# A change to a kernel

A Trainium2 kernel in raw Bass. Each change is traced through the code before it is run; then its result is given, and at the end why.

## The inputs

From the reference program:

~~~python
kernel_name = 'mk_gnn_resnorm_d2_gnn_r8_2baa54'
~~~

The reference program's inputs, by name, type and shape:

~~~text
x: float32 [12500, 128]
src: int32 [412500]
dst: int32 [412500]
edge_attr_4: float32 [412500, 4]
edge_attr_64: float32 [412500, 64]
node_vec1: float32 [12500, 1]
L0_gnn_W1: float32 [128, 128]
L0_gnn_b1: float32 [128]
L0_gnn_W2: float32 [128, 128]
L0_gnn_b2: float32 [128]
L1_gnn_W_sc0: float32 [32, 32]
L1_gnn_W_sc1: float32 [32, 32]
L1_gnn_W_l1_0: float32 [32, 32]
L1_gnn_W_l1_1: float32 [32, 32]
L1_gnn_W_fc1: float32 [64, 64]
L1_gnn_W_fc2: float32 [64, 128]
L1_gnn_W_l2_A0: float32 [32, 32]
L1_gnn_W_l2_B0: float32 [32, 32]
L1_gnn_W_l2_C1: float32 [32, 32]
L1_gnn_W_l2_D1: float32 [32, 32]
L1_gnn_W_l3_A: float32 [32, 1]
L1_gnn_W_l3_B: float32 [32, 1]
~~~

## The kernel

This version passes the check below. Parts that the changes do not touch are left out, as marked.

~~~python
from contextlib import ExitStack
import numpy as np
import concourse.bass as bass
from concourse import mybir
from concourse.alu_op_type import AluOpType as ALU
ACT = mybir.ActivationFunctionType
AX = mybir.AxisListType
F32 = mybir.dt.float32
BF16 = mybir.dt.bfloat16
I32 = mybir.dt.int32
I16 = mybir.dt.int16
F16 = mybir.dt.float16
P = 128
N = 12500
E = 412500
D = 128
MUL = 32
ES = 64
NB = -(-N // P)
TAIL = N - (NB - 1) * P
T = 8
GE = P * T
# ... lines 23 to 28 stand in the diff
PEELED = 8
AHEAD = 4
assert PEELED % AHEAD == 0 and NQ % AHEAD == 0
EPS = 1e-5
HI = NB
WIN = 5
# ... lines 35 to 78 left out
    full = [P] * QB
# ... lines 80 to 85 left out
def staged_steps(engine, stages, slots=2):
# ... lines 87 to 107 left out
def later(g, n):
    return not isinstance(g, int) or g >= n
def worked_out(engine, reg, value):
    if isinstance(value, int):
        return value
    engine.reg_mov(reg, value)
    return reg
class Bounds:
    def __init__(self, engine, name, c):
        self.engine, self.c = engine, c
# ... lines 118 to 120 left out
    def load_next(self, g, slot):
        if slot % 2 == 1 and (not isinstance(g, int) or g + 1 < NG):
            self.load(g + 1, (slot // 2 + 1) % 2)
# ... lines 124 to 129 left out
        def sb(name, shape, dt=F32):
            return ctx.enter_context(nc.sbuf_tensor(name, shape, dt))
        def sem(name):
            c.past_semaphores.append(ctx.enter_context(nc.semaphore(name)))
            return c.past_semaphores[-1]
# ... lines 135 to 148 left out
        self.loaded = sem("weights_loaded")
        self.iotas = sem("iotas_made")
        self.cleared = sem("weights_cleared")
# ... lines 152 to 224 left out
class BoundsTable:
    def __init__(self, nc, ctx, c, dst_groups, bounds_dram, base_dram):
        self.nc = nc
        self.c, self.dst_groups, self.bounds_dram, self.base_dram = c, dst_groups, bounds_dram, base_dram
        def sb(name, shape, dt=F32):
            return ctx.enter_context(nc.sbuf_tensor(name, shape, dt))
        def sem(name):
            c.past_semaphores.append(ctx.enter_context(nc.semaphore(name)))
            return c.past_semaphores[-1]
# ... lines 234 to 241 stand in the diff
        self.step = sem("bt_step")
        self.moved = sem("bt_moved")
        self.counts = [min(P, NG - P * i) for i in range(TC)]
    def load(self, sp):
        for i, n in enumerate(self.counts):
# ... lines 247 to 253 stand in the diff
        sp.wait_ge(self.moved, 32)
        sp.dma_start(c.bounds[:], self.bounds_dram.rearrange("(a g) e -> a (g e)", a=1)).then_inc(self.moved, 16)
        sp.dma_start(c.base[:], self.base_dram.partition_broadcast(P)).then_inc(self.moved, 16)
        sp.wait_ge(self.moved, 64)
    def work_out(self, dve):
        dve.memset(self.least[:], 0)
        dve.memset(self.most[:], 0).then_inc(self.step, 1)
        dve.wait_ge(self.step, 1)
        dve.wait_ge(self.landed, 16 * TC)
        for i, n in enumerate(self.counts):
            dve.tensor_reduce(self.least[0:n, i:i + 1], self.dst[0:n, i, :], AX.X, ALU.min)
# ... lines 265 to 277 stand in the diff
        def sem(n):
            c.past_semaphores.append(ctx.enter_context(nc.semaphore("w_" + n)))
            return c.past_semaphores[-1]
        near_landed, staged_landed = c.near_landed, c.staged_landed
        consts = Constants(nc, ctx, c, w)
        bounds = BoundsTable(nc, ctx, c, dst_groups, bounds_dram, base_dram)
        def sb(n, shape, dt=F32):
            return ctx.enter_context(nc.sbuf_tensor("w_" + n, shape, dt))
# ... lines 286 to 296 left out
        past = sb("past", [P, 4, WP], BF16)
# ... lines 298 to 310 left out
        rel = sb("rel", [P, 2, EW], BF16)
# ... lines 312 to 324 left out
        turned = [ctx.enter_context(nc.psum_tensor(f"w_turned{i}", [P, 2, 2, P], F32)) for i in range(2)]
        landed, iotas, made, past_ready, past_used, quad_ready, rows_ready = [
            sem(n) for n in ("landed", "iotas", "made", "past_ready", "past_used", "quad_ready", "rows_ready")]
        taken, chain, split, turned_ready, kept, degree_ready, total_ready, all_ready, stored = [
            sem(n) for n in ("taken", "chain", "split", "turned_ready", "kept", "degree_ready", "total_ready",
                             "all_ready", "stored")]
        vec_cleared, vec_landed, vec_ready = [sem(n) for n in ("vec_cleared", "vec_landed", "vec_ready")]
        LINKS = 4
# ... lines 333 to 477 left out
        def sb(n, shape, dt=F32):
            return ctx.enter_context(nc.sbuf_tensor("a_" + n, shape, dt))
        def sem(n):
            c.past_semaphores.append(ctx.enter_context(nc.semaphore("a_" + n)))
            return c.past_semaphores[-1]
# ... lines 483 to 485 left out
        ident = sb("ident", [P, P], BF16)
# ... lines 487 to 489 left out
        sums = ctx.enter_context(nc.psum_tensor("a_sums", [P, 2 * PAIRS, 512], F32))
        over_d = ctx.enter_context(nc.psum_tensor("a_over_d", [P, 2, 512], F32))
        iotas, tables, hot_ready, hot_used, pair_kept, pair_summed = [
            sem(n) for n in ("iotas", "tables", "hot_ready", "hot_used", "pair_kept", "pair_summed")]
        stored = [sem(f"stored{i}") for i in range(2)]
        pairs = BWIN // 2
        both = 2 * WIN
# ... lines 497 to 576 left out
        def sb(n, shape, dt=F32):
            return ctx.enter_context(nc.sbuf_tensor("s_" + n, shape, dt))
        def sem(n):
            return ctx.enter_context(nc.semaphore("s_" + n))
        ends = sb("ends", [P, 2 * T], I32)
# ... lines 582 to 589 left out
        least = sb("least", [P, 2, HI])
        root = sb("root", [P, 2, HI])
        rows = sb("rows", [NB, P])
        counts = ctx.enter_context(nc.psum_tensor("s_counts", [P, 2, 512], F32))
        turned = ctx.enter_context(nc.psum_tensor("s_turned", [P, 512], F32))
        ends_landed, chain, hot_ready, counts_ready, group_past, done, root_ready, turned_ready, landed = [
            sem(n) for n in ("ends_landed", "chain", "hot_ready", "counts_ready", "group_past", "done", "root_ready",
                             "turned_ready", "landed")]
        LINKS = 3
# ... lines 599 to 606 left out
                with groups(sp, "sp") as g:
# ... lines 608 to 663 left out
def convolve_counts(nc, c, name, table, a_dram, acc, scaled=None):
    ctx = ExitStack()
    with ctx:
        def sb(n, shape, dt=F32):
            return ctx.enter_context(nc.sbuf_tensor(f"{name}_{n}", shape, dt))
        def sem(n):
            return ctx.enter_context(nc.semaphore(f"{name}_{n}"))
# ... lines 671 to 674 left out
        sums = [ctx.enter_context(nc.psum_tensor(f"{name}_sums{i}", [P, 2, BLK], F32)) for i in range(2)]
# ... lines 676 to 678 left out
        cleared, ready, part0, rest_ready, part1, parts_ready, a_used, sums_kept = [
            sem(n) for n in ("cleared", "ready", "part0", "rest_ready", "part1", "parts_ready", "a_used", "sums_kept")]
        flat = acc[:].rearrange("p b n -> p (b n)")
# ... lines 682 to 691 left out
        with nc.Block() as block:
# ... lines 693 to 776 left out
            def _(pe):
                for s in range(NSPAN):
                    if s >= 2:
                        pe.wait_ge(sums_kept, s - 1)
                    for i in range(NHC):
# ... lines 782 to 790 left out
                        mm.then_inc(a_used, 1)
def convolve_rest(nc, c, name, table, edges, acc):
    ctx = ExitStack()
    with ctx:
        def sb(n, shape, dt=F32):
            return ctx.enter_context(nc.sbuf_tensor(f"{name}_{n}", shape, dt))
        def sem(n):
            return ctx.enter_context(nc.semaphore(f"{name}_{n}"))
        ends = sb("ends", [P, 2 * T], I32)
# ... lines 800 to 806 stand in the diff
                             "group_past")]
        def groups(engine, label):
            count = engine.alloc_register(f"{name}_{label}_groups")
            engine.load(count, c.slow_groups[0:1, 0:1])
            return engine.Fori(0, count)
        with nc.Block() as block:
            @block.sync
            def _(sp):
                with groups(sp, "sp") as g:
                    sp.wait_ge(group_past, sp.snap(g + 1))
                    sp.dma_start(ends[:], edges[bass.ds(g, 1)].rearrange("a p e -> p (a e)")).then_inc(ends_landed, 16)
            @block.gpsimd
            def _(pool):
                landed_reg = pool.alloc_register(f"{name}_pool_landed")
                with groups(pool, "pool") as g:
# ... lines 822 to 824 left out
                    for t in range(T):
# ... lines 826 to 828 left out
                        ).then_inc(rows_landed, 16)
            @block.vector
            def _(dve):
                dve.sem_inc(group_past, 1)
                visits = dve.alloc_register(f"{name}_dve_visits")
                rels = dve.alloc_register(f"{name}_dve_rels")
                first, past = [dve.alloc_register(f"{name}_dve_{n}") for n in ("first", "past")]
                dve.reg_mov(visits, 0)
                dve.reg_mov(rels, 0)
                with groups(dve, "dve") as g:
                    dve.wait_ge(ends_landed, dve.snap(g * 16 + 16))
                    dve.tensor_scalar(rel[:], ends[:, T:2 * T], c.base[:, bass.ds(g, 1)], c.ok_far[:, 0:1],
# ... lines 841 to 856 stand in the diff
            @block.tensor
            def _(pe):
                visits = pe.alloc_register(f"{name}_pe_visits")
                first, past = [pe.alloc_register(f"{name}_pe_{n}") for n in ("first", "past")]
                pe.reg_mov(visits, 1)
# ... lines 862 to 872 stand in the diff
    ctx = ExitStack()
    with ctx:
        agg = ctx.enter_context(nc.sbuf_tensor("n1_agg", [P, 2, QB, P], F32))
        bias = ctx.enter_context(nc.sbuf_tensor("n1_bias", [P, 2, QB, D], F32))
        out = ctx.enter_context(nc.sbuf_tensor("n1_out", [P, 2, QB, D], F32))
        prod = [ctx.enter_context(nc.psum_tensor(f"n1_prod{b}", [P, QB, D], F32)) for b in range(2)]
# ... lines 879 to 937 left out
        sb = lambda n, shape: ctx.enter_context(nc.sbuf_tensor(name + n, shape, F32))
# ... lines 939 to 944 left out
        self.reg = nc.vector.alloc_register(name + "stats_due")
# ... lines 946 to 989 left out
def second_nodes(nc, c, x, acc, x1_dram, table, skip_dram):
    ctx = ExitStack()
    with ctx:
        def sb(n, shape):
            return ctx.enter_context(nc.sbuf_tensor("n2_" + n, shape, F32))
        def sem(n):
            return ctx.enter_context(nc.semaphore("n2_" + n))
        agg = sb("agg", [P, 2, QB, P])
# ... lines 998 to 1005 left out
        turned = ctx.enter_context(nc.psum_tensor("n2_turned", [P, QB, P], F32))
        both = [ctx.enter_context(nc.psum_tensor(f"n2_both{b}", [P, QB, 2 * D], F32)) for b in range(2)]
        agg_ready, prod_ready, xb_ready, y_ready, x1_ready, turned_ready, x1t_ready, both_ready, feat_ready, tail = [
            sem(n) for n in ("agg_ready", "prod_ready", "xb_ready", "y_ready", "x1_ready", "turned_ready",
                             "x1t_ready", "both_ready", "feat_ready", "tail")]
        s.semaphores(sem)
        landed = [sem(f"landed{i}") for i in range(AHEAD)]
        x1_stored = [sem(f"x1_stored{i}") for i in range(2)]
        feat_stored = [sem(f"feat_stored{i}") for i in range(2)]
        with nc.Block() as block:
# ... lines 1016 to 1045 left out
                def turn(i, b, blocks):
                    act.wait_ge(turned_ready, i + 1)
                    if later(i, 2):
                        act.wait_ge(both_ready, i - 1)
                    act.activation(x1t[:, b, 0:len(blocks)], turned[:, 0:len(blocks)], ACT.Copy
                                   ).then_inc(x1t_ready, 1)
# ... lines 1052 to 1070 left out
                def turn(i, b, blocks):
                    pe.wait_ge(x1_ready, i + 1)
                    if later(i, 1):
                        pe.wait_ge(x1t_ready, i)
                    for j, n in enumerate(blocks):
                        mm = pe.transpose(turned[:, j, 0:n], x1[0:n, b, j], c.ident[0:n, 0:n])
                    mm.then_inc(turned_ready, 1)
# ... lines 1078 to 1105 left out
            def _(dve):
                dve.memset(turned[:], 0.0)
                s.clear(dve)
                def residual(i, b, blocks):
# ... lines 1110 to 1117 left out
                    last.then_inc(y_ready, 1)
# ... lines 1119 to 1121 left out
                def normalise(i, b, blocks):
                    s.invert_root(dve, i, b, blocks)
                    if later(i, 2):
                        dve.wait_ge(turned_ready, i - 1)
# ... lines 1126 to 1132 stand in the diff
            return ctx.enter_context(nc.sbuf_tensor("t_" + n, shape, dt))
        def ps(n, shape=(P, 512)):
# ... lines 1135 to 1383 stand in the diff
            return ctx.enter_context(nc.sbuf_tensor("n3_" + n, shape, F32))
        def sem(n):
            return ctx.enter_context(nc.semaphore("n3_" + n))
        W = D + 1
        agg = sb("agg", [P, 2, 2, QB, P])
# ... lines 1389 to 1404 left out
        landed = [sem(f"landed{i}") for i in range(AHEAD)]
        stored = [sem(f"stored{i}") for i in range(2)]
        with nc.Block() as block:
            @block.sync
            def _(sp):
                def load(i, slot, blocks):
                    if later(i, AHEAD):
                        sp.wait_ge(mix_ready, i - (AHEAD - 1))
                    for dst, src in ((x1, x1_dram), (skip, skip_dram)):
                        for p, sl, rows in rows_of(src, i, blocks):
                            sp.dma_start(dst[p, slot, sl], rows).then_inc(tail if blocks[-1] < P else landed[slot], 16)
                def store(i, slot, blocks):
                    b = slot % 2
                    sp.wait_ge(out_ready, i + 1)
                    for p, sl, rows in rows_of(out_dram, i, blocks):
                        sp.dma_start(rows, out[p, b, sl]).then_inc(stored[b], 16)
# ... lines 1421 to 1424 left out
            def _(act):
                def stage_sums(i, b, blocks):
# ... lines 1427 to 1434 stand in the diff
                act.activation(cos[:], cos_arg[:], ACT.Sin).then_inc(trig_ready, 1)
                act.activation(sin[:], sin_arg[:], ACT.Sin).then_inc(trig_ready, 1)
# ... lines 1437 to 1470 left out
            def _(pe):
                def body(i, b, blocks):
# ... lines 1473 to 1479 left out
                    mm.then_inc(conv_ready, 1)
                node_steps(pe, body)
            @block.vector
            def _(dve):
                dve.memset(raw[:], 0.0)
                s.clear(dve)
                def keep(i, b, blocks):
                    dve.wait_ge(conv_ready, i + 1)
                    pairs = [(j, 2, P) for j in range(0, QB, 2)] if blocks[-1] == P else [
# ... lines 1489 to 1495 stand in the diff
                dve.wait_ge(conv_kept, NQ + 1)
                def link(n, ins):
                    ins.then_inc(angles, 1)
                    dve.wait_ge(angles, n)
                link(1, dve.tensor_tensor(angle[:], raw[:], c.node_vec[:], ALU.mult))
# ... lines 1501 to 1510 left out
                def residual(i, slot, blocks):
                    b = slot % 2
                    dve.wait_ge(mix_ready, i + 1)
                    if later(i, AHEAD):
# ... lines 1515 to 1521 stand in the diff
                    dve.wait_ge(y_ready, i + 1)
                    s.statistics(dve, y[:, slot], i, b, blocks)
                def normalise(i, slot, blocks):
                    if later(i, 2):
# ... lines 1526 to 1532 stand in the diff
    base_dram = dram("base_dram", [TC * P])
    degree_dram = dram("degree_dram", [WG * P * WIN])
    table_0, table_1, table_2 = (dram(f"table_{i}", [N, D]) for i in range(3))
    x1_dram = dram("x1_dram", [N, D])
    skip_dram = dram("skip_dram", [N, D])
# ... lines 1538 to 1541 left out
    with ctx:
        def sb(name, shape, dt=F32):
            return ctx.enter_context(nc.sbuf_tensor(name, shape, dt))
# ... lines 1545 to 1548 left out
        c.iota = sb("c_iota", [P, P])
        c.ident = sb("c_ident", [P, P])
# ... lines 1551 to 1555 left out
        c.w_fc1 = sb("c_w_fc1", [2 * ES, 2 * ES])
        c.w_fc2 = sb("c_w_fc2", [2 * ES, 2 * P])
        c.bounds = sb("c_bounds", [1, TC * P * 2], I32)
        c.base = sb("c_base", [P, TC * P])
        c.node_vec = sb("c_node_vec", [P, NB])
# ... lines 1561 to 1563 left out
        with nc.sbuf_tensor("lo_pair", [P, WG * P, 2, 2], BF16) as lo_pair, \
                nc.sbuf_tensor("key_t", [P, 2, WG * P], F32) as key_t:
# ... lines 1566 to 1569 left out
        with nc.sbuf_tensor("acc_0", [D, NB + 1, P], F32) as acc:
            convolve_counts(nc, c, "c1", x, a_dram, acc, table_0)
            convolve_rest(nc, c, "r1", table_0, edges, acc)
            first_nodes(nc, c, acc, table_1)
# ... lines 1574 to 1583 stand in the diff
def kernel(**inputs):
    import concourse.bacc as bacc
    from concourse.bass_utils import run_bass_kernel_spmd
    src, dst = np.asarray(inputs["src"]), np.asarray(inputs["dst"])
    full = (NG - 1) * GE
    repeated = full - (E - GE)
    src_groups = np.concatenate([src[:full], src[E - GE:]]).reshape(NG, P, T)
# ... lines 1591 to 1596 stand in the diff
    edge_rows = np.concatenate([src_rows, dst_rows], axis=1)
    marks = dst_rows[:, ROW - 1].reshape(RT, MARKS)
    nc = bacc.Bacc("TRN2", target_bir_lowering=False, num_devices=1)
    arrays = {}
    def given(name, a):
        a = np.ascontiguousarray(a)
        arrays[f"in_{name}"] = a
        return nc.dram_tensor(f"in_{name}", a.shape, mybir.dt.from_np(a.dtype), kind="ExternalInput").ap()
    x = given("x", inputs["x"])
    edges_d = given("edges", edges)
# ... lines 1607 to 1617 stand in the diff
~~~

## The check

Each version is built for the chip and then run in the instruction-level simulator with its race detector on. The run must end, and the outputs must be finite and agree with the reference within bounds. A version can fail by a data race, a semaphore race, a deadlock, NaN or inf, wrong values, a read of memory that it has not written, or a refusal by the build. The simulator fills memory that was never written with NaN and refuses most reads of bytes that still belong to an earlier tile.

## Change 1, to the kernel above

~~~diff
--- before.py
+++ after.py
@@ -23,6 +23,9 @@
 NG = -(-E // GE)
 SLOTS = 8
 FAR = 1 << 14
+WIDE = 64
+HID = T // 2 * P
+PACK = HID + T * 4 + 2 * T
 TC = -(-NG // P)
 QB = 4
 NQ = (NB - 1) // QB
@@ -234,8 +237,6 @@
         self.dst = sb("bt_dst", [P, TC, GE], I32)
         self.least = sb("bt_least", [P, TC], I32)
         self.most = sb("bt_most", [P, TC], I32)
-        self.most_in = sb("bt_most_in", [P, TC], I32)
-        self.most_block = sb("bt_most_block", [P, TC], I32)
         self.bounds = sb("bt_bounds", [P, TC, 2], I32)
         self.base = sb("bt_base", [P, TC])
         self.landed = sem("bt_landed")
@@ -247,7 +248,7 @@
             sp.dma_start(self.dst[0:n, i, :], self.dst_groups[P * i:P * i + n, :]).then_inc(self.landed, 16)
     def store(self, sp):
         c = self.c
-        sp.wait_ge(self.step, 7)
+        sp.wait_ge(self.step, 5)
         with self.nc.allow_non_contiguous_dma(reason="a table of a few numbers per partition"):
             sp.dma_start(self.bounds_dram.rearrange("(c p) e -> p c e", p=P), self.bounds[:]).then_inc(self.moved, 16)
             sp.dma_start(self.base_dram.rearrange("(c p) -> p c", p=P), self.base[:]).then_inc(self.moved, 16)
@@ -265,13 +266,9 @@
             last = dve.tensor_reduce(self.most[0:n, i:i + 1], self.dst[0:n, i, :], AX.X, ALU.max)
         last.then_inc(self.step, 1)
         dve.wait_ge(self.step, 2)
-        dve.tensor_scalar(self.most_in[:], self.most[:], float(NB * P - 1), None, ALU.min).then_inc(self.step, 1)
-        dve.tensor_scalar(self.bounds[:, :, 0], self.least[:], 7, None, ALU.arith_shift_right).then_inc(self.step, 1)
-        dve.wait_ge(self.step, 4)
-        dve.tensor_scalar(self.most_block[:], self.most_in[:], 7, None, ALU.arith_shift_right).then_inc(self.step, 1)
-        dve.wait_ge(self.step, 5)
-        dve.tensor_scalar(self.bounds[:, :, 1], self.most_block[:], 1.0, None, ALU.add).then_inc(self.step, 1)
-        dve.tensor_scalar(self.base[:], self.bounds[:, :, 0], float(P), None, ALU.mult).then_inc(self.step, 1)
+        dve.tensor_scalar(self.bounds[:, :, 1], self.most[:], float(N - 1), 1.0, ALU.min, ALU.add).then_inc(self.step, 1)
+        dve.tensor_copy(self.bounds[:, :, 0], self.least[:]).then_inc(self.step, 1)
+        dve.tensor_copy(self.base[:], self.least[:]).then_inc(self.step, 1)
 def find_windows(nc, c, w, edge_rows, marks, dst_groups, node_vec, bounds_dram, base_dram, degree_dram, lo_pair, key_t):
     ctx = ExitStack()
     with ctx:
@@ -800,7 +797,8 @@
         rows = sb("rows", [P, T, D])
         near = sb("near", [P, T])
         rel = sb("rel", [P, T])
-        hot = sb("hot", [P, T, P])
+        hot = sb("hot", [P, T, WIDE])
+        flat = acc[:].rearrange("p b n -> p (b n)")
         sums = ctx.enter_context(nc.psum_tensor(f"{name}_sums", [P, 512], F32))
         ends_landed, rows_landed, rel_ready, hot_ready, sums_ready, sums_added, group_past = [
             sem(n) for n in ("ends_landed", "rows_landed", "rel_ready", "hot_ready", "sums_ready", "sums_added",
@@ -841,16 +839,17 @@
                                       ALU.subtract, ALU.add).then_inc(rel_ready, 1)
                     dve.reg_add(rels, rels, 1)
                     dve.load([first, past], c.bounds[0:1, bass.ds(g * 2, 2)])
-                    with dve.Fori(first, past) as blk:
+                    with dve.Fori(first, past, WIDE) as node:
+                        at = dve.snap(node, min_val=0, max_val=N - 1)
                         dve.wait_ge(rel_ready, rels)
-                        dve.tensor_tensor(hot[:], c.iota[:, None, 0:P].to_broadcast([P, T, P]),
-                                          rel[:, :, None].to_broadcast([P, T, P]), ALU.is_equal).then_inc(hot_ready, 1)
+                        dve.tensor_tensor(hot[:], c.iota[:, None, 0:WIDE].to_broadcast([P, T, WIDE]),
+                                          rel[:, :, None].to_broadcast([P, T, WIDE]), ALU.is_equal).then_inc(hot_ready, 1)
                         dve.reg_add(visits, visits, 1)
                         dve.wait_ge(hot_ready, visits)
-                        dve.tensor_scalar(rel[:], rel[:], float(-P), None, ALU.add).then_inc(rel_ready, 1)
+                        dve.tensor_scalar(rel[:], rel[:], float(-WIDE), None, ALU.add).then_inc(rel_ready, 1)
                         dve.reg_add(rels, rels, 1)
                         dve.wait_ge(sums_ready, visits)
-                        dve.tensor_tensor(acc[:, blk, :], acc[:, blk, :], sums[:, 0:P], ALU.add
+                        dve.tensor_tensor(flat[:, bass.ds(at, WIDE)], flat[:, bass.ds(at, WIDE)], sums[:, 0:WIDE], ALU.add
                                           ).then_inc(sums_added, 1)
                         dve.wait_ge(sums_added, visits)
                     dve.sem_inc(group_past, 1)
@@ -862,11 +861,11 @@
                 with groups(pe, "pe") as g:
                     rows_due = pe.snap(g * (16 * T) + 16 * T)
                     pe.load([first, past], c.bounds[0:1, bass.ds(g * 2, 2)])
-                    with pe.Fori(first, past):
+                    with pe.Fori(first, past, WIDE):
                         pe.wait_ge(rows_landed, rows_due)
                         pe.wait_ge(hot_ready, visits)
                         for t in range(T):
-                            mm = pe.matmul(sums[:, 0:P], rows[:, t, :], hot[:, t, :], start=t == 0, stop=t == T - 1)
+                            mm = pe.matmul(sums[:, 0:WIDE], rows[:, t, :], hot[:, t, :], start=t == 0, stop=t == T - 1)
                         mm.then_inc(sums_ready, 1)
                         pe.reg_add(visits, visits, 1)
 def first_nodes(nc, c, acc, table):
@@ -1126,7 +1125,7 @@
                         dve.wait_ge(x1_stored[b], (i - b) * 8)
                     s.apply(dve, y[:, b], x1[:, b], i, b, blocks).then_inc(x1_ready, 1)
                 staged_steps(dve, [residual, normalise])
-def product_edges(nc, c, table, edges, attr, scalars, acc_ad, acc_bc):
+def product_edges(nc, c, table, packed, acc):
     ctx = ExitStack()
     with ctx:
         def sb(n, shape, dt=F32):
@@ -1135,249 +1134,195 @@
             return ctx.enter_context(nc.psum_tensor("t_" + n, list(shape), F32))
         def sem(n):
             return ctx.enter_context(nc.semaphore("t_" + n))
-        ends = sb("ends", [P, SLOTS, 2 * T], I32)
-        attrs = sb("attrs", [P, SLOTS, T, 4])
-        scal = sb("scal", [P, SLOTS, T * ES])
+        group = sb("group", [P, SLOTS, PACK])
         rows = sb("rows", [P, SLOTS, T, D])
-        scal_t = sb("scal_t", [P, T // 2 * P])
-        hidden = sb("hidden", [P, T // 2 * P])
+        hidden = sb("hidden", [P, HID])
         ad = sb("ad", [P, 2, T, 2 * MUL])
         cg = sb("cg", [P, T, MUL])
         ge = sb("ge", [P, T, 3, MUL])
         dot = sb("dot", [P, T, MUL])
-        dot3 = sb("dot3", [P, T, MUL])
         msg_ad = sb("msg_ad", [P, 2, T, D])
         msg_bc = sb("msg_bc", [P, 2, T, D])
         rel = sb("rel", [P, T])
-        hot = sb("hot", [P, 2, T, P])
-        sums = ps("sums", (P, 2, 512))
-        turned = ps("turned")
-        layer1 = ps("layer1")
+        hot = sb("hot", [P, T, WIDE])
+        sums = ps("sums", (P, 4, P))
+        layer1 = [ps(f"layer1{i}") for i in range(2)]
         weight = [ps(f"weight{i}", (P, T, 4 * MUL)) for i in range(2)]
         loaded = [sem(f"loaded{i}") for i in range(SLOTS)]
         rows_landed = [sem(f"rows_landed{i}") for i in range(SLOTS)]
-        groups_past, cleared, rel_ready, hot_ready, sums_ready, sums_added = [
-            sem(n) for n in ("groups_past", "cleared", "rel_ready", "hot_ready", "sums_ready", "sums_added")]
-        turned_ready, scal_t_ready, layer1_ready, hidden_ready, weight_ready, msg_ready, chain_sem = [
-            sem(n) for n in ("turned_ready", "scal_t_ready", "layer1_ready", "hidden_ready", "weight_ready",
-                             "msg_ready", "chain")]
-        ad_ready = sem("ad_ready")
+        layer1_ready, hidden_ready, weight_ready, ad_ready, ge_ready, cg_ready, dot_ready, msg_ready = [
+            sem(n) for n in ("layer1_ready", "hidden_ready", "weight_ready", "ad_ready", "ge_ready", "cg_ready",
+                             "dot_ready", "msg_ready")]
+        rel_set, rel_ready, hot_ready, sums_ready, sums_added = [
+            sem(n) for n in ("rel_set", "rel_ready", "hot_ready", "sums_ready", "sums_added")]
+        flat = acc[:].rearrange("p h b n -> p h (b n)")
+        def ends_of(slot):
+            return group[:, slot, HID + 4 * T:PACK].bitcast(I32)
+        def attrs_of(slot):
+            return group[:, slot, HID:HID + 4 * T].rearrange("p (t k) -> p t k", k=4)
+        def in_range(g):
+            return not isinstance(g, int) or g < NG
         with nc.Block() as block:
             @block.sync
             def _(sp):
-                past_reg, landed_reg = sp.alloc_register("t_sp_past"), sp.alloc_register("t_sp_landed")
+                past = sp.alloc_register("t_sp_past")
+                sp.reg_mov(past, 0)
                 def body(g, slot, r):
-                    at = g * GE if not isinstance(g, int) else min(g * GE, E - GE)
                     if later(g, SLOTS):
-                        past = worked_out(sp, past_reg, g - (SLOTS - 1))
-                        landed = worked_out(sp, landed_reg, r * (16 * T))
-                        sp.wait_ge(turned_ready, past)
-                    sp.dma_start(scal[:, slot], scalars[bass.ds(at, GE), :].rearrange("(p t) e -> p (t e)", t=T)
-                                 ).then_inc(loaded[slot], 16)
-                    if later(g, SLOTS):
-                        sp.wait_ge(groups_past, past)
-                        sp.wait_ge(rows_landed[slot], landed)
-                    sp.dma_start(ends[:, slot, :], edges[bass.ds(g, 1)].rearrange("a p e -> p (a e)")
-                                 ).then_inc(loaded[slot], 16)
-                    if later(g, SLOTS):
+                        sp.reg_add(past, past, 1)
                         sp.wait_ge(msg_ready, past)
-                    sp.dma_start(attrs[:, slot].rearrange("p t k -> p (t k)"),
-                                 attr[bass.ds(at, GE), :].rearrange("(p t) e -> p (t e)", t=T)
+                    sp.dma_start(group[:, slot, :], packed[bass.ds(g, 1)].rearrange("a p e -> p (a e)")
                                  ).then_inc(loaded[slot], 16)
                 split_groups(sp, body)
             @block.gpsimd
             def _(pool):
-                landed_reg, past_reg = pool.alloc_register("t_pool_landed"), pool.alloc_register("t_pool_past")
+                landed, past = pool.alloc_register("t_pool_landed"), pool.alloc_register("t_pool_past")
+                pool.reg_mov(landed, 0)
+                pool.reg_mov(past, 0)
                 def body(g, slot, r):
-                    landed = worked_out(pool, landed_reg, r * 48 + 48)
-                    past = worked_out(pool, past_reg, g - (SLOTS - 1))
-                    pool.wait_ge(loaded[0], 48)
+                    if slot == 0:
+                        pool.reg_add(landed, landed, 16)
+                    pool.wait_ge(loaded[0], 16)
                     pool.wait_ge(loaded[slot], landed)
                     if later(g, SLOTS):
+                        pool.reg_add(past, past, 1)
                         pool.wait_ge(msg_ready, past)
                     for t in range(T):
                         pool.indirect_dma_start(
                             out=rows[:, slot, t, :], out_offset=None, in_=table,
-                            in_offset=bass.IndirectOffsetOnAxis(ap=ends[:, slot, t:t + 1], axis=0),
+                            in_offset=bass.IndirectOffsetOnAxis(ap=ends_of(slot)[:, t:t + 1], axis=0),
                         ).then_inc(rows_landed[slot], 16)
                 split_groups(pool, body)
             @block.scalar
             def _(act):
-                def turn(g):
-                    act.wait_ge(turned_ready, g + 1)
-                    if later(g, 1):
-                        act.wait_ge(layer1_ready, g)
-                    act.activation(scal_t[:], turned[:], ACT.Copy).then_inc(scal_t_ready, 1)
-                def hide(g):
-                    act.wait_ge(layer1_ready, g + 1)
-                    if later(g, 1):
-                        act.wait_ge(weight_ready, g)
-                    act.activation(hidden[:], layer1[:], ACT.Silu, scale=0.125).then_inc(hidden_ready, 1)
-                def scale_ad(g, slot, r):
-                    act.wait_ge(loaded[slot], r * 48 + 48)
-                    if later(g, 2):
-                        act.wait_ge(msg_ready, g - 1)
-                    act.wait_ge(weight_ready, g + 1)
+                now = act.alloc_register("t_act_now")
+                act.reg_mov(now, 1)
+                def hide(slot):
+                    act.wait_ge(layer1_ready, now)
+                    act.activation(hidden[:], layer1[slot % 2][:], ACT.Silu, scale=0.125).then_inc(hidden_ready, 1)
+                def scale_ad(slot):
+                    act.wait_ge(weight_ready, now)
                     for t in range(T):
                         mul = act.activation(ad[:, slot % 2, t], weight[slot % 2][:, t, 0:2 * MUL], ACT.Copy,
-                                             scale=attrs[:, slot, t, 0:1])
+                                             scale=attrs_of(slot)[:, t, 0:1])
                     mul.then_inc(ad_ready, 1)
-                turn(0)
                 hide(0)
-                turn(1)
-                scale_ad(0, 0, 0)
+                scale_ad(0)
+                act.reg_add(now, now, 1)
                 hide(1)
                 def body(g, slot, r):
-                    if not isinstance(g, int) or g + 2 < NG:
-                        turn(g + 2)
-                    if not isinstance(g, int) or g + 1 < NG:
-                        scale_ad(g + 1, (slot + 1) % SLOTS, r + (slot + 1) // SLOTS)
-                    if not isinstance(g, int) or g + 2 < NG:
-                        hide(g + 2)
+                    if in_range(g + 1):
+                        scale_ad((slot + 1) % SLOTS)
+                    if in_range(g + 2):
+                        act.reg_add(now, now, 1)
+                        hide(slot)
                 split_groups(act, body)
             @block.tensor
             def _(pe):
-                visits = pe.alloc_register("t_pe_visits")
+                now, landed, visits = [pe.alloc_register(f"t_pe_{n}") for n in ("now", "landed", "visits")]
                 bounds = Bounds(pe, "t_pe_bound", c)
                 bounds.load(0, 0)
-                side = pe.alloc_register("t_pe_side")
-                pe.reg_mov(visits, 1)
-                pe.reg_mov(side, 0)
-                def turn(g, slot, r):
-                    pe.wait_ge(loaded[slot], r * 48 + 48)
-                    if later(g, 1):
-                        pe.wait_ge(scal_t_ready, g)
-                    for j in range(T // 2):
-                        mm = pe.transpose(turned[:, j * P:(j + 1) * P], scal[:, slot, j * P:(j + 1) * P],
-                                          c.ident[:])
-                    mm.then_inc(turned_ready, 1)
-                def layer_1(g):
-                    pe.wait_ge(scal_t_ready, g + 1)
-                    if later(g, 1):
-                        pe.wait_ge(hidden_ready, g)
-                    pe.matmul(layer1[:], c.w_fc1[:], scal_t[:], start=True, stop=True).then_inc(layer1_ready, 1)
-                def layer_2(g, b):
-                    pe.wait_ge(hidden_ready, g + 1)
-                    if later(g, 2):
-                        pe.wait_ge(msg_ready, g - 1)
+                pe.reg_mov(now, 1)
+                pe.reg_mov(landed, 16)
+                pe.reg_mov(visits, 0)
+                def layer_1(slot):
+                    pe.wait_ge(loaded[slot], landed)
+                    pe.matmul(layer1[slot % 2][:], c.w_fc1[:], group[:, slot, 0:HID], start=True, stop=True
+                              ).then_inc(layer1_ready, 1)
+                def layer_2(b):
+                    pe.wait_ge(hidden_ready, now)
                     for j in range(T // 2):
                         mm = pe.matmul(weight[b][:, 2 * j:2 * j + 2, :], hidden[:, j * P:(j + 1) * P],
                                        c.w_fc2[:], start=True, stop=True)
                     mm.then_inc(weight_ready, 1)
-                turn(0, 0, 0)
                 layer_1(0)
-                turn(1, 1, 0)
-                layer_2(0, 0)
                 layer_1(1)
+                layer_2(0)
                 def body(g, slot, r):
                     first, past = bounds.of(slot)
-                    if not isinstance(g, int) or g + 2 < NG:
-                        turn(g + 2, (slot + 2) % SLOTS, r + (slot + 2) // SLOTS)
-                    if not isinstance(g, int) or g + 1 < NG:
-                        layer_2(g + 1, (slot + 1) % 2)
+                    if in_range(g + 1):
+                        pe.reg_add(now, now, 1)
+                        layer_2((slot + 1) % 2)
                     bounds.load_next(g, slot)
-                    if not isinstance(g, int) or g + 2 < NG:
-                        layer_1(g + 2)
-                    msg_due = pe.snap(g + 1)
-                    with pe.Fori(first, past):
-                        of = pe.snap(side, min_val=0, max_val=1)
-                        pe.wait_ge(msg_ready, msg_due)
+                    if in_range(g + 2):
+                        if (slot + 2) % SLOTS == 0:
+                            pe.reg_add(landed, landed, 16)
+                        layer_1((slot + 2) % SLOTS)
+                    with pe.Fori(first, past, WIDE):
+                        pe.reg_add(visits, visits, 1)
                         pe.wait_ge(hot_ready, visits)
-                        for t in range(T):
-                            pe.matmul(sums[:, of, 0:P], msg_ad[:, slot % 2, t, :], hot[:, of, t, :],
-                                      start=t == 0, stop=t == T - 1)
-                        for t in range(T):
-                            mm = pe.matmul(sums[:, of, P:2 * P], msg_bc[:, slot % 2, t, :], hot[:, of, t, :],
-                                           start=t == 0, stop=t == T - 1)
+                        for h, msg in enumerate((msg_ad, msg_bc)):
+                            for t in range(T):
+                                mm = pe.matmul(sums[:, 0, h * WIDE:(h + 1) * WIDE], msg[:, slot % 2, t, :],
+                                               hot[:, t, :], start=t == 0, stop=t == T - 1)
                         mm.then_inc(sums_ready, 1)
-                        pe.reg_mod(side, visits, 2)
-                        pe.reg_add(visits, visits, 1)
                 split_groups(pe, body)
             @block.vector
             def _(dve):
-                dve.memset(acc_ad[:], 0.0)
-                dve.memset(acc_bc[:], 0.0)
-                dve.memset(sums[:], 0.0).then_inc(cleared, 1)
-                dve.wait_ge(cleared, 1)
-                visits = dve.alloc_register("t_dve_visits")
-                rels = dve.alloc_register("t_dve_rels")
-                before = dve.alloc_register("t_dve_before")
-                side = dve.alloc_register("t_dve_side")
-                side_before = dve.alloc_register("t_dve_side_before")
+                dve.memset(acc[:, 0], 0.0)
+                dve.memset(acc[:, 1], 0.0)
+                dve.memset(sums[:], 0.0).then_inc(sums_ready, 1)
+                now, landed, visits, before = [dve.alloc_register(f"t_dve_{n}")
+                                               for n in ("now", "landed", "visits", "before")]
                 bounds = Bounds(dve, "t_dve_bound", c)
                 bounds.load(0, 0)
-                dve.reg_mov(visits, 0)
-                dve.reg_mov(rels, 0)
-                dve.reg_mov(before, NB)
-                dve.reg_mov(side, 0)
-                dve.reg_mov(side_before, 1)
-                LINKS = 5
+                for reg in (now, landed, visits, before):
+                    dve.reg_mov(reg, 0)
                 def add_sums():
-                    at = dve.snap(before, min_val=0, max_val=NB)
-                    of = dve.snap(side_before, min_val=0, max_val=1)
+                    at = dve.snap(before, min_val=0, max_val=N - 1)
+                    both = sums[:, 0, :].rearrange("p (h n) -> p h n", h=2)
                     dve.wait_ge(sums_ready, visits)
-                    dve.wait_ge(sums_added, visits)
-                    dve.tensor_tensor(acc_ad[:, at, :], acc_ad[:, at, :], sums[:, of, 0:P], ALU.add)
-                    dve.tensor_tensor(acc_bc[:, at, :], acc_bc[:, at, :], sums[:, of, P:2 * P], ALU.add
+                    dve.tensor_tensor(flat[:, :, bass.ds(at, WIDE)], flat[:, :, bass.ds(at, WIDE)], both, ALU.add
                                       ).then_inc(sums_added, 1)
-                def messages(g, slot, r):
+                def messages(slot):
                     b = slot % 2
                     w = weight[b]
-                    e0 = attrs[:, slot, :, 0:1]
-                    e1 = attrs[:, slot, :, 1:4]
+                    e1 = attrs_of(slot)[:, :, 1:4]
                     g0 = rows[:, slot, :, 0:MUL]
                     g1 = rows[:, slot, :, MUL:D].rearrange("p t (k u) -> p t k u", k=3)
-                    base = g * LINKS
                     wide = [P, T, 3, MUL]
-                    dve.wait_ge(loaded[slot], r * 48 + 48)
-                    dve.wait_ge(rows_landed[slot], r * (16 * T) + 16 * T)
-                    if later(g, 1):
-                        dve.wait_ge(msg_ready, g)
-                    dve.tensor_tensor(ge[:], g1, e1[:, :, :, None].to_broadcast(wide), ALU.mult
-                                      ).then_inc(chain_sem, 1)
-                    dve.wait_ge(ad_ready, g + 1)
-                    dve.tensor_tensor(cg[:], w[:, :, 2 * MUL:3 * MUL], g0, ALU.mult).then_inc(chain_sem, 1)
+                    if slot == 0:
+                        dve.reg_add(landed, landed, 16 * T)
+                    dve.reg_add(now, now, 1)
+                    dve.wait_ge(rows_landed[slot], landed)
+                    dve.tensor_tensor(ge[:], g1, e1[:, :, :, None].to_broadcast(wide), ALU.mult).then_inc(ge_ready, 1)
+                    dve.wait_ge(ad_ready, now)
+                    dve.tensor_tensor(cg[:], w[:, :, 2 * MUL:3 * MUL], g0, ALU.mult).then_inc(cg_ready, 1)
                     dve.tensor_tensor(msg_ad[:, b, :, MUL:D].rearrange("p t (k u) -> p t k u", k=3),
                                       ad[:, b, :, None, MUL:2 * MUL].to_broadcast(wide), g1, ALU.mult)
-                    dve.tensor_tensor(msg_ad[:, b, :, 0:MUL], ad[:, b, :, 0:MUL], g0, ALU.mult
-                                      ).then_inc(chain_sem, 1)
-                    bounds.load_next(g, slot)
-                    dve.wait_ge(chain_sem, base + 3)
-                    dve.tensor_tensor(dot[:], ge[:, :, 0], ge[:, :, 1], ALU.add).then_inc(chain_sem, 1)
+                    dve.tensor_tensor(msg_ad[:, b, :, 0:MUL], ad[:, b, :, 0:MUL], g0, ALU.mult)
+                    dve.wait_ge(ge_ready, now)
+                    dve.tensor_reduce(dot[:], ge[:].rearrange("p t k u -> p t u k"), AX.X, ALU.add
+                                      ).then_inc(dot_ready, 1)
+                    dve.wait_ge(cg_ready, now)
                     dve.tensor_tensor(msg_bc[:, b, :, MUL:D].rearrange("p t (k u) -> p t k u", k=3),
                                       cg[:, :, None, :].to_broadcast(wide),
                                       e1[:, :, :, None].to_broadcast(wide), ALU.mult)
-                    dve.wait_ge(chain_sem, base + 4)
-                    dve.tensor_tensor(dot3[:], dot[:], ge[:, :, 2], ALU.add).then_inc(chain_sem, 1)
-                    dve.wait_ge(chain_sem, base + 5)
-                    dve.tensor_tensor(msg_bc[:, b, :, 0:MUL], w[:, :, 3 * MUL:4 * MUL], dot3[:], ALU.mult
+                    dve.wait_ge(dot_ready, now)
+                    dve.tensor_tensor(msg_bc[:, b, :, 0:MUL], w[:, :, 3 * MUL:4 * MUL], dot[:], ALU.mult
                                       ).then_inc(msg_ready, 1)
                 def body(g, slot, r):
                     first, past = bounds.of(slot)
-                    messages(g, slot, r)
-                    dve.wait_ge(loaded[slot], r * 48 + 48)
-                    dve.wait_ge(rel_ready, rels)
-                    dve.tensor_scalar(rel[:], ends[:, slot, T:2 * T], c.base[:, bass.ds(g, 1)], None,
-                                      ALU.subtract).then_inc(rel_ready, 1)
-                    dve.reg_add(rels, rels, 1)
-                    with dve.Fori(first, past) as blk:
-                        to = dve.snap(side, min_val=0, max_val=1)
-                        dve.wait_ge(rel_ready, rels)
-                        dve.tensor_tensor(hot[:, to], c.iota[:, None, 0:P].to_broadcast([P, T, P]),
-                                          rel[:, :, None].to_broadcast([P, T, P]), ALU.is_equal
+                    ends = ends_of(slot)
+                    dve.tensor_scalar(rel[:], ends[:, T:2 * T], c.base[:, bass.ds(g, 1)], float(WIDE),
+                                      ALU.subtract, ALU.add).then_inc(rel_set, 1)
+                    messages(slot)
+                    bounds.load_next(g, slot)
+                    with dve.Fori(first, past, WIDE) as node:
+                        dve.reg_add(visits, visits, 1)
+                        dve.wait_ge(rel_set, now)
+                        dve.tensor_scalar(rel[:], rel[:], float(-WIDE), None, ALU.add).then_inc(rel_ready, 1)
+                        add_sums()
+                        dve.wait_ge(rel_ready, visits)
+                        dve.wait_ge(sums_added, visits)
+                        dve.tensor_tensor(hot[:], c.iota[:, None, 0:WIDE].to_broadcast([P, T, WIDE]),
+                                          rel[:, :, None].to_broadcast([P, T, WIDE]), ALU.is_equal
                                           ).then_inc(hot_ready, 1)
-                        add_sums()
-                        dve.reg_add(visits, visits, 1)
-                        dve.reg_add(rels, rels, 1)
-                        dve.reg_mov(before, blk)
-                        dve.reg_mov(side_before, side)
-                        dve.reg_mod(side, visits, 2)
-                        dve.wait_ge(hot_ready, visits)
-                        dve.tensor_scalar(rel[:], rel[:], float(-P), None, ALU.add).then_inc(rel_ready, 1)
-                    dve.sem_inc(groups_past, 1)
+                        dve.reg_mov(before, node)
                 split_groups(dve, body)
+                dve.reg_add(visits, visits, 1)
                 add_sums()
-def last_nodes(nc, c, acc_ad, acc_bc, x1_dram, skip_dram, out_dram):
+def last_nodes(nc, c, acc, x1_dram, skip_dram, out_dram):
     ctx = ExitStack()
     with ctx:
         def sb(n, shape):
@@ -1427,8 +1372,8 @@
                     k = len(blocks)
                     if later(i, 2):
                         act.wait_ge(conv_ready, i - 1)
-                    act.activation(agg[:, b, 0, 0:k], acc_ad[:, bass.ds(i * QB, k), :], ACT.Copy)
-                    act.activation(agg[:, b, 1, 0:k], acc_bc[:, bass.ds(i * QB, k), :], ACT.Copy
+                    act.activation(agg[:, b, 0, 0:k], acc[:, 0, bass.ds(i * QB, k), :], ACT.Copy)
+                    act.activation(agg[:, b, 1, 0:k], acc[:, 1, bass.ds(i * QB, k), :], ACT.Copy
                                    ).then_inc(agg_ready, 1)
                 node_steps(act, stage_sums)
                 act.wait_ge(angles, 9)
@@ -1489,7 +1434,7 @@
                         (j, 1, n) for j, n in enumerate(blocks)]
                     for j, k, n in pairs:
                         both = conv[b][0:n, j // 2, (j % 2) * W:(j % 2 + k) * W].rearrange("p (k w) -> p k w", k=k)
-                        dve.tensor_copy(acc_ad[0:n, bass.ds(i * QB + j, k), :], both[:, :, 0:D])
+                        dve.tensor_copy(acc[0:n, 0, bass.ds(i * QB + j, k), :], both[:, :, 0:D])
                         last = dve.tensor_copy(raw[0:n, bass.ds(i * QB + j, k)], both[:, :, D])
                     last.then_inc(conv_kept, 1)
                 node_steps(dve, keep)
@@ -1515,7 +1460,7 @@
                         dve.wait_ge(out_ready, i - (AHEAD - 1))
                     for j, n in enumerate(blocks):
                         at = bass.ds(i * QB + j, 1)
-                        last = dve.scalar_tensor_tensor(y[0:n, slot, j], acc_ad[0:n, at, :].rearrange("p a d -> p (a d)"),
+                        last = dve.scalar_tensor_tensor(y[0:n, slot, j], acc[0:n, 0, at, :].rearrange("p a d -> p (a d)"),
                                                         sin_vec[0:n, at], mix[0:n, b, j], ALU.mult, ALU.add)
                     last.then_inc(y_ready, 1)
                     dve.wait_ge(s.set_up, 1)
@@ -1526,7 +1471,7 @@
                         dve.wait_ge(out_ready, i - 1)
                     s.invert_and_shift(dve, i, slot % 2, blocks)
                 staged_steps(dve, [residual, normalise], AHEAD)
-def gnn_kernel(nc, x, edges, edge_rows, marks, dst_groups, attr, scalars, node_vec, w, out):
+def gnn_kernel(nc, x, edges, edge_rows, marks, dst_groups, packed, node_vec, w, out):
     def dram(name, shape, dt=F32):
         return nc.dram_tensor(name, shape, dt, kind="Internal").ap()
     bounds_dram = dram("bounds_dram", [TC * P, 2], I32)
@@ -1574,10 +1519,9 @@
             convolve_counts(nc, c, "c2", table_1, a_dram, acc)
             convolve_rest(nc, c, "r2", table_1, edges, acc)
             second_nodes(nc, c, x, acc, x1_dram, table_2, skip_dram)
-        with nc.sbuf_tensor("acc_ad", [D, NB + 1, P], F32) as acc_ad, \
-                nc.sbuf_tensor("acc_bc", [D, NB + 1, P], F32) as acc_bc:
-            product_edges(nc, c, table_2, edges, attr, scalars, acc_ad, acc_bc)
-            last_nodes(nc, c, acc_ad, acc_bc, x1_dram, skip_dram, out)
+        with nc.sbuf_tensor("acc", [D, 2, NB + 1, P], F32) as acc:
+            product_edges(nc, c, table_2, packed, acc)
+            last_nodes(nc, c, acc, x1_dram, skip_dram, out)
 WEIGHTS = ["L0_gnn_W1", "L0_gnn_b1", "L0_gnn_W2", "L0_gnn_b2", "L1_gnn_W_sc0", "L1_gnn_W_sc1", "L1_gnn_W_l1_0",
            "L1_gnn_W_l1_1", "L1_gnn_W_fc1", "L1_gnn_W_fc2", "L1_gnn_W_l2_A0", "L1_gnn_W_l2_B0", "L1_gnn_W_l2_C1",
            "L1_gnn_W_l2_D1", "L1_gnn_W_l3_A", "L1_gnn_W_l3_B"]
@@ -1591,6 +1535,16 @@
     far = np.full(repeated, FAR, dst.dtype)
     dst_groups = np.concatenate([dst[:full], far, dst[full:]]).reshape(NG, GE)
     edges = np.concatenate([src_groups, dst_groups.reshape(NG, P, T)], axis=2)
+    packed = np.empty((NG, P, PACK), np.float32)
+    for name, k in (("edge_attr_64", ES), ("edge_attr_4", 4)):
+        a = np.asarray(inputs[name])
+        a = np.concatenate([a[:full], a[E - GE:]]).reshape(NG, P, T, k)
+        if k == ES:
+            a = a.reshape(NG, P, T // 2, 2 * ES).transpose(0, 3, 2, 1)
+            packed[:, :, 0:HID] = a.reshape(NG, P, HID)
+        else:
+            packed[:, :, HID:HID + 4 * T] = a.reshape(NG, P, 4 * T)
+    packed[:, :, HID + 4 * T:] = edges.astype(np.int32).view(np.float32)
     padded = ROWS * ROW - E
     src_rows = np.concatenate([src, np.zeros(padded, src.dtype)]).reshape(ROWS, ROW)
     dst_rows = np.concatenate([dst, np.full(padded, FAR, dst.dtype)]).reshape(ROWS, ROW)
@@ -1607,11 +1561,10 @@
     edge_rows_d = given("edge_rows", edge_rows)
     marks_d = given("marks", marks)
     dst_d = given("dst_groups", dst_groups)
-    attr = given("edge_attr_4", inputs["edge_attr_4"])
-    scalars = given("edge_attr_64", inputs["edge_attr_64"])
+    packed_d = given("packed", packed)
     node_vec = given("node_vec1", inputs["node_vec1"])
     w = {name: given(name, inputs[name]) for name in WEIGHTS}
     out = nc.dram_tensor("out_0", [N, D], F32, kind="ExternalOutput").ap()
-    gnn_kernel(nc, x, edges_d, edge_rows_d, marks_d, dst_d, attr, scalars, node_vec, w, out)
+    gnn_kernel(nc, x, edges_d, edge_rows_d, marks_d, dst_d, packed_d, node_vec, w, out)
     result = run_bass_kernel_spmd(nc, [arrays], core_ids=[0])
     return result.results[0]["out_0"]
~~~

### Trace

1. Hunks in order.
- Constants WIDE=64, HID=512, PACK=512+32+16=560.
- BoundsTable drops two tiles, `store` waits for step 5, and bounds become node numbers rather than blocks of 128.
- `convolve_rest`: `hot` and the sums become 64 wide, loops step by WIDE, and `acc` is addressed through `flat`.
- - `product_edges`: one `packed` load per group, transposes removed, `layer1` doubled, `sums` in one bank, `hot` single, and most semaphore waits reworked.
- `last_nodes`: `acc[:, 0]` and `acc[:, 1]` replace the two accumulators.
- Host: builds `packed`; `gnn_kernel` and its inputs follow.

2. BoundsTable count. `step` gets 1 from the memsets, 2 from the last reduce, then three increments, giving 5, and `sp.wait_ge(self.step, 5)` agrees. The two copies and the tensor_scalar read only `least` and `most`, covered by `dve.wait_ge(self.step, 2)`. The pair `ALU.min, ALU.add` gives min(most, 12499)+1, at most 12500.

3. Are the windows in bounds? `at` is at most 12499 and 12499+64=12563, while (NB+1)*P = 99*128 = 12672, so `flat` holds it. FAR is 16384 and base is at most 12499; a last window ends below 12563, so a FAR entry never matches. Every group has least < past, hence at least one visit. The slow degree function has its lines left out; the printed part shows tiles of width HI and no use of bounds.

4. `convolve_rest` loop. DVE writes `hot`, PE multiplies after `hot_ready`, DVE waits `sums_ready` then adds, then waits `sums_added`. The next `hot` write follows `sums_ready`, so the PE has finished with the old one. Counts are as before, and `rel` drops by 64 per visit to match the new step.

5. Space in `product_edges`. SBUF: `scal`, `scal_t`, `dot3` and half or more of `hot` leave; `group` is 8*560*4=17920 bytes against 17920 for the three old tiles. It shrinks overall. PSUM: `sums` is 4*128*4=2048 bytes, one bank; `layer1` two; `weight` two each. Seven banks in all.

6. PE and ACT pipeline. PE opens with layer_1(0), layer_1(1), layer_2(0). In body(0) `now`=2, layer_2(1) waits `hidden_ready` 2, then layer_1(2) overwrites `layer1[0]`; hidden 0 was read by then. At g=6, (6+2)%8==0 raises `landed` to 32, right for slot 0's second load. ACT `hide(g+2)` overwrites `hidden` after scale_ad(g+1) waited `weight_ready` g+2, so layer_2(g+1) has finished. ACT reads attributes only after a chain through layer_1's `pe.wait_ge(loaded[slot], landed)`. Those close.

7. Weight and message reuse. layer_2(g+1) overwrites the bank pair that messages(g-1) read; PE reached body(g) after visits of g-1, each behind a `hot_ready` that DVE issued after messages(g-1). The Trainium skill states the VectorE queue is strict FIFO, and `hot` follows the message writes there. msg buffers of g-2 are free by messages(g), since the first visit of g-1 waited `sums_ready` past the last visit of g-2.

8. Sums counting. The memset posts `sums_ready`=1; visit 1 waits 1, adds zeros at node 0, posts `sums_added`=1, then writes `hot`. PE's increment brings 2, met by visit 2. PE cannot increment before DVE passes the wait for 1, so the two incrementers do not confuse. The closing `reg_add(visits, visits, 1)` and `add_sums()` wait for V+1. Bank `sums` is read only between PE's visits, because `hot` is written after `sums_added`. Two accumulation groups in the bank run one after the other, so the second start flag clears bits of a finished group only.

9. Same-engine hazards on `rel`: the decrement waits `rel_set` or the previous `rel_ready`; the earlier `hot` only reads `rel`, and the skill's VectorE page has the next op start after the earlier op's inputs are consumed. No failure seen there.

10. Moved read: who orders `ends` against its load? The old body had `dve.wait_ge(loaded[slot], r * 48 + 48)`, both in `messages` and before the `rel` op. No DVE wait on `loaded` remains. The new body begins with `dve.tensor_scalar(rel[:], ends[:, T:2 * T], c.base[:, bass.ds(g, 1)], ...)`, and only after that does `messages` wait on `rows_landed[slot]`. Is the order carried by another chain?

11. Middle trip g≥2: PE body(g-2) ran layer_1(g), which waited `loaded` for g's slot, before its visits of g-2; DVE waited for those visits' `sums_ready` during g-1. Ordered. Trip g=1: PE waited `loaded[1]` in layer_1(1) before layer_2(0), whose `weight_ready` leads to `ad_ready` 1, which DVE awaited in messages(0). Ordered.

12. Trip g=0: DVE issues three memsets, with no wait, then register loads and moves, then body(0), whose first engine instruction reads `group[:, 0, 552:560]`. The first DVE waits are in `messages`, after it. SP's `dma_start(group[:, 0, :], ...)` is issued in the same Block with `loaded[0]` as its only signal, and DVE never waits on that. `split_groups` and part of `Bounds` are left out; the printed calls pass them no semaphore of the load. So the DMA write and the DVE read of slot 0 are unordered.

13. Does it show as unwritten bytes or as a race? The memsets cover 2*12672 fp32 elements per partition, at one element per cycle about 26 µs, while the load moves 286720 bytes, a few µs. The data has probably landed by then, so values would be right, but timing is not an order. A race detector reports the pair.

14. Slot reuse. SP waits `msg_ready` for g-8, after that group's `rel` read in DVE order; this also closes Pool's offsets and the rows. Only the first load is open.

15. `last_nodes` and host packing: `transpose(0, 3, 2, 1)` yields partition = half-and-feature, then pair, then edge row, which is what the old transposes made. `acc[:, 0]` takes the kept result as `acc_ad` did. Both close.

16. Weighing: the single finding is the first trip's unguarded read of `ends` against the slot 0 load, present on every schedule as a missing order. The forecast is a data race, with an unwritten read as the lesser possibility.

Verdict before the run: it fails with a data race (chance of passing: 10 in 100).

### Result

The version failed with a data race.

~~~text
RaceCondition: Single-core race (core 0)
READ(t_group) without proper synchronization with prior op WRITE(t_group) that updates t_loaded0 to 16, but this READ only waited on t_loaded0 >= 0. The prior op is SDMA packets on HWDGE queue of SP (qSPDynamicHW) engines 0,1,2,3,4,5,6,7,8,9,10,11,12,13,14,15 (#954 on engine 0).
Prior Instruction I-42651 :  SP DMACopy out=[dt.float32@t_group_set:[[4480, 128], [1, 560]]] in=[dt.float32@in_packed_set:[[560, 128], [1, 560]]] queue=qSPDynamicHW mode=Copy oob_is_err=True cce_op=AluOpType.bypass single_packet=False ant_dge_precooked=True  update:S[t_loaded0]+=16
Current Instruction I-44208 : DVE TensorScalarPtr out=[dt.float32@t_rel_set:[[8, 128], [1, 8]]] in=[dt.int32@t_group_set+552:[[4480, 128], [1, 8]], dt.float32@c_base_set:[[512, 128], [1, 1]], 64] op0=AluOpType.subtract reverse0=False op1=AluOpType.add reverse1=False apply_transpose=False is_tensor_scalar_addr=False is_scalar_tensor_tensor=False is_tensor_tensor_scan=False negate_second_output=False  update:S[t_rel_set]++1
~~~

## Trying a fix

Step 12 found this fault. I-44208 is its `rel` op, reading `t_group_set+552` (`ends`, slot 0); I-42651 is SP's slot 0 load, adding 16 to `t_loaded0`. DVE held only `>= 0`; one wait for 16 before its first trip supplies the order.

~~~diff
--- before.py
+++ after.py
@@ -1320,4 +1320,5 @@
                                           ).then_inc(hot_ready, 1)
                         dve.reg_mov(before, node)
+                dve.wait_ge(loaded[0], 16)
                 split_groups(dve, body)
                 dve.reg_add(visits, visits, 1)
~~~

The wait puts the slot 0 load before DVE's first read of `ends`; later trips keep the chains of step 11. SP's next increment of `loaded[0]` follows `msg_ready` 1, hence this wait, so the count is safe. The load waits on nothing from DVE, so no cycle forms. Memory is unchanged. The remaining risk is a fault hidden later in `product_edges`, such as `rel` being rewritten just after `hot` reads it, or in `last_nodes`. A pass is likely. Chance of passing: 83 in 100.

The patched version failed with a data race.

~~~text
RaceCondition: Single-core race (core 0)
WRITE(t_rel) without proper synchronization with prior op READ(t_rel) which is DVE instruction #6510, but this WRITE is only synchronized with DVE instructions through #6509.
Prior Instruction I-44242 : DVE TensorTensor wait:S[t_sums_added]>=R[DVE_t_dve_visits] out=[dt.float32@t_hot_set:[[512, 128], [1, 512]]] in=[dt.float32@c_iota_set:[[128, 128], [0, 8], [1, 64]], dt.float32@t_rel_set:[[8, 128], [1, 8], [0, 64]]] op=AluOpType.is_equal  update:S[t_hot_ready]++1
[cut]
~~~

### A second try, on top of the first

The run shows the first try's cause gone: the slot 0 message is absent, and a second race it hid now shows. DVE #6510, I-44242, reads `t_rel` to make `hot`; a later write of `t_rel` knows DVE only through #6509. The current instruction is cut. In the loop `hot` waits `sums_added`, covering the add before it, so likely #6509. After `hot` comes only `reg_mov`; then the next visit's decrement, or the next group's subtraction, writes `rel`. `rel_set` and `rel_ready` count earlier writes, never this read. The change removed `dve.wait_ge(hot_ready, visits)` before the decrement, and step 9 excused it wrongly. A repair must await each `hot` before either writer. At the end of the visit one wait covers both. `convolve_rest` still has its wait; `ge`, `cg` and `dot` are covered by later waits.

~~~diff
--- before.py
+++ after.py
@@ -1319,4 +1319,5 @@
                                           rel[:, :, None].to_broadcast([P, T, WIDE]), ALU.is_equal
                                           ).then_inc(hot_ready, 1)
+                        dve.wait_ge(hot_ready, visits)
                         dve.reg_mov(before, node)
                 dve.wait_ge(loaded[0], 16)
~~~

Visit v has made v increments of `hot_ready`, all by DVE, and `visits` is v there, so the wait is exact and cannot deadlock: `hot` itself waits on nothing issued after it. Both writers of `rel` then follow the read. No memory is added. Other rewrites by DVE of what DVE itself used in `product_edges` are separated by `dot_ready` or `sums_added` waits. A fault in left-out code or `last_nodes` remains possible; a pass is likely. Chance of passing: 86 in 100.

The patched version passed the check.

The check ran through with both waits in place; the patched version was not run on a chip. The patch cures both races. The second message is cut before the instruction that writes `rel`, so which of the two writers raced is not shown; the second wait stands before both. It orders little beyond that: the next DVE operation after it is itself a write of `rel`, in the next visit or the next group, except at the last visit, where it only precedes the closing `add_sums()`. That wait was tested only together with `dve.wait_ge(loaded[0], 16)`. No other printed place needs mending.

## Why change 1 failed

For the load, the deciding rule is that only the full 16 means all data landed, as the DMA page of the Trainium skill states. The old kernel had `dve.wait_ge(loaded[slot], r * 48 + 48)` ahead of the `rel` subtraction. On a chip the order is equally absent: the `acc` memsets, 25344 elements and about 26 µs, would likely cover the load, but a delay is not an order (not run).

For `rel`, the check's rule is that a write after a read, both VectorE operations, needs a wait that reaches the read or an explicit drain between them, and queue order did not count for it. Before the change `dve.wait_ge(hot_ready, visits)` stood between the two. Whether a chip would overwrite `rel` too early was not shown; the skill's VectorE page calls the gap between operations no data-visibility fence.

The trace in hindsight. The forecast of a data race was right, and step 12 decided the first one. Step 13's doubt between unwritten bytes and a race is settled as the race.

The weighing in step 16, a single finding, fell short: a second race lay behind the first. Step 9 had looked at the very pair, `hot` reading `rel` and the decrement writing it, and passed it on the ground that a later operation starts after the earlier one's inputs are consumed. The check did not accept that ground, and the same VectorE page also says that a next operation that is not held starts earlier.

Step 7's use of DVE order is of another kind: PE waits on `hot_ready`, an increment of a DVE operation issued after the message writes. It stands unchanged in the patched version, which passed. Steps 8, 11 and 14 hold with it. Step 12 noted that `split_groups` and part of `Bounds` are left out.

To carry over. When a change merges loads or thins out semaphore waits, take each engine's first read of the loaded buffer in the first trip and name the wait, direct or through another engine, that reaches the load's full 16. A chain that orders later trips may not exist yet in trip 0. Then, for each buffer rewritten in a loop, name the wait that reaches its last reader, even when reader and writer share an engine.
